# A change to a kernel

A Trainium2 kernel in raw Bass for eight cores. Each change is traced through the code before it is run; then its result is given, and at the end why.

## The inputs

The reference program's inputs, by name, type and shape, before any split over the cores:

~~~text
x: float32 [4, 128, 64, 160]
L0_conv_w1: float32 [128, 128]
L0_conv_b1: float32 [128]
L0_conv_g1: float32 [128]
L0_conv_be1: float32 [128]
L0_conv_m1: float32 [128]
L0_conv_v1: float32 [128]
L0_conv_off_w: float32 [27, 256, 3, 3]
L0_conv_off_b: float32 [27]
L0_conv_dcn_w: float32 [128, 128, 3, 3]
L0_conv_dcn_b: float32 [128]
L0_conv_g2: float32 [128]
L0_conv_be2: float32 [128]
L0_conv_m2: float32 [128]
L0_conv_v2: float32 [128]
L1_conv_kernel_td: float32 [128, 1, 9, 128]
L1_conv_kernel_dt: float32 [128, 1, 9, 128]
L1_conv_kernel_lr: float32 [128, 1, 9, 128]
L1_conv_kernel_rl: float32 [128, 1, 9, 128]
~~~

## The kernel

This version passes the check below.

~~~python
from contextlib import ExitStack
import numpy as np
import concourse.bass as bass
from concourse import mybir
F32 = mybir.dt.float32
I32 = mybir.dt.int32
U32 = mybir.dt.uint32
ALU = mybir.AluOpType
ACT = mybir.ActivationFunctionType
B, C, H, W = 4, 128, 64, 160
P = 128
CORES = 8
CORE_OF_IMAGE = (0, 2, 4, 6)
WP = W + 2
PADDED = (H + 2) * WP + 2
TAPS = 9
CORNERS = 4
PATCH = CORNERS * C
TABLE_W = W + 2
TABLE_ROWS = (H + 2) * TABLE_W
TR, TC = 4, 32
BLOCKS, JT = H // TR, W // TC
TILES = BLOCKS * JT
ROUNDS = 3 * TILES
BLOCK_ROUNDS = 3 * JT
OFFS = 3 * TAPS
KX = 3
STRIDE = 32
SLOTS = 3
GROUP_TAPS = 3
PAIRED = (0, 1)
SP = 4
SW = W + 2 * SP
COL = H + 2 * SP
V_STEPS, H_STEPS = H - 1, W - 1
CUT_FIRST, CUT_STEPS = 100, 11
EPS = 1e-5
STATS = H // 2
N_CONST = 2 * P + JT * 2 * TAPS + OFFS
assert TR * TC == P and C == P and JT * TAPS <= P
def shape_constants():
    c = np.zeros((P, N_CONST), np.float32)
    c[:, 0:P] = np.eye(P, dtype=np.float32)
    c[:, P:2 * P] = np.kron(np.eye(C // 4), np.full((4, 4), 0.25))
    p, tap = np.arange(P), np.arange(TAPS)
    at = np.zeros((P, JT, 2, TAPS), np.float32)
    at[:, :, 0, :] = (p // TC)[:, None, None] + (tap // 3 - 1)
    at[:, :, 1, :] = (p % TC)[:, None, None] + (np.arange(JT) * TC)[None, :, None] + (tap % 3 - 1)
    c[:, 2 * P:N_CONST - OFFS] = at.reshape(P, -1)
    for kx in range(KX):
        c[kx * STRIDE:kx * STRIDE + OFFS, N_CONST - OFFS:] = np.eye(OFFS, dtype=np.float32)
    return c
def feat_units(b):
    return range(0, 3) if b == 0 else range(2 * b + 1, min(2 * b + 3, H // 2))
def first_fill(b):
    return sum(len(feat_units(k)) + 2 for k in range(b))
def chunk_rows(b):
    return (0, TR + 2) if b == 0 else (b * TR + 2, b * TR + TR + 2)
def build(nc, x, xflip, table, consts, params, w1t, offw, offb, dcnw, sweepw, out):
    with ExitStack() as ctx:
        def sb(name, shape, dt=F32):
            return ctx.enter_context(nc.sbuf_tensor(name, shape, dt))
        def sem(name):
            return ctx.enter_context(nc.semaphore(name))
        cst = sb("cst", [P, N_CONST])
        ident, avg4 = cst[:, 0:P], cst[:, P:2 * P]
        pixel_yx = cst[:, 2 * P:N_CONST - OFFS].rearrange("p (j n) -> p j n", j=JT)
        sum_kx = cst[0:KX * STRIDE, N_CONST - OFFS:]
        prm = sb("prm", [P, 10])
        w1_sb = sb("w1_sb", [P, C])
        w1r = sb("w1r", [P, C])
        offw_sb = sb("offw_sb", [P, 6, KX * STRIDE])
        offb_sb = sb("offb_sb", [P, OFFS])
        dcn_sb = sb("dcn_sb", [P, TAPS, C])
        mean_w = sb("mean_w", [P, JT, C])
        bn = sb("bn", [P, 8])
        inv1, inv2, c1, c2 = (bn[:, k:k + 1] for k in (2, 3, 4, 5))
        c1n = sb("c1n", [P, 1])
        stat = sb("stat", [P, STATS, 6])
        mv = sb("mv", [P, 2])
        dev = sb("dev", [P, 4])
        norm = sb("norm", [P, 2, 2])
        img = sb("img", [P, H, W])
        shared = sb("shared", [P, max(PADDED, H * SW)])
        flip = shared[:, 0:PADDED]
        state = shared[:, 0:H * SW].rearrange("p (h w) -> p h w", w=SW)
        featx = sb("featx", [P, PADDED])
        out_cols = featx[:, 0:W * H].rearrange("p (w h) -> p w h", h=H)
        ysb = sb("ysb", [P, JT, TR, TC])
        base = sb("base", [P, JT, OFFS])
        off = sb("off", [P, JT, OFFS])
        fl_i = sb("fl_i", [P, JT, 2 * TAPS], I32)
        gt = sb("gt", [P, JT, 2 * TAPS])
        fl = sb("fl", [P, JT, 2 * TAPS])
        frac = sb("frac", [P, JT, 2 * TAPS])
        row_no = sb("row_no", [P, JT, TAPS])
        mask = sb("mask", [P, JT, TAPS])
        wa = sb("wa", [P, JT, TAPS])
        wb = sb("wb", [P, JT, TAPS])
        low = sb("low", [P, JT, 2 * TAPS])
        idx = sb("idx", [P, 2, JT, TAPS], U32)
        wts = sb("wts", [P, 2, JT, TAPS, CORNERS])
        inside = sb("inside", [P, P])
        inside_t = sb("inside_t", [P, 2, P])
        corners = sb("corners", [P, SLOTS, TAPS, PATCH])
        free_slot = (TILES - SLOTS) % SLOTS
        sweep_w = corners[:, free_slot].rearrange("p k n -> p (k n)").rearrange("p (s k o) -> p s k o", s=4, o=C)
        samp = sb("samp", [P, 3, GROUP_TAPS * P])
        dcn_mean = samp[:].rearrange("p u n -> p (u n)")[:, 0:JT * P].rearrange("p (j n) -> p j n", j=JT)
        pre = sb("pre", [P, 2, TR, TC])
        col = sb("col", [P, 2, COL])
        def bank(name):
            return ctx.enter_context(nc.psum_tensor(name, [P, 512], F32))
        turned = [bank(f"turned{u}") for u in range(3)]
        pacc = [bank(f"pacc{u}") for u in range(2)]
        pconv = [bank(f"pconv{u}") for u in range(2)]
        poff = bank("poff")
        psmall, pinside = pacc[1], poff[:, 2 * P:3 * P]
        const_in = sem("const_in")
        w1_in = sem("w1_in")
        offw_in = sem("offw_in")
        dcn_in = sem("dcn_in")
        sweep_w_in = [sem(f"sweep_w_in{s}") for s in range(4)]
        x_in = [sem(f"x_in{b}") for b in range(BLOCKS)]
        flip_in = [sem(f"flip_in{b}") for b in range(BLOCKS)]
        zeroed = sem("zeroed")
        bn_step = sem("bn_step")
        bn_root = sem("bn_root")
        stats_done = sem("stats_done")
        gn_step = sem("gn_step")
        avg_mm = sem("avg_mm")
        gn_root = sem("gn_root")
        norm_ready = sem("norm_ready")
        w1_scaled = sem("w1_scaled")
        c1_mm = sem("c1_mm")
        c1_ready = sem("c1_ready")
        dcn_scaled = sem("dcn_scaled")
        mean_mm = sem("mean_mm")
        mean_kept = sem("mean_kept")
        mean_turned = sem("mean_turned")
        mean_ready = sem("mean_ready")
        flip_ready = sem("flip_ready")
        conv_mm = sem("conv_mm")
        conv_kept = sem("conv_kept")
        off_mm = sem("off_mm")
        calc = sem("calc")
        off_ready = sem("off_ready")
        mask_ready = sem("mask_ready")
        idx_ready = sem("idx_ready")
        wts_ready = sem("wts_ready")
        inside_ready = sem("inside_ready")
        inside_mm = sem("inside_mm")
        inside_kept = sem("inside_kept")
        fetched = [[sem(f"fetched{s}_{u}") for u in range(3)] for s in range(SLOTS)]
        scaled = sem("scaled")
        blended = sem("blended")
        turn_mm = sem("turn_mm")
        samp_ready = sem("samp_ready")
        acc_mm = sem("acc_mm")
        acc_done = sem("acc_done")
        pre_ready = sem("pre_ready")
        pre_sum = sem("pre_sum")
        mid_ready = sem("mid_ready")
        pads_zero = sem("pads_zero")
        state_norm = sem("state_norm")
        row_mm = sem("row_mm")
        row_ready = sem("row_ready")
        col_mm = sem("col_mm")
        col_ready = sem("col_ready")
        col_kept = sem("col_kept")
        out_ready = sem("out_ready")
        out_saved = sem("out_saved")
        BLENDS = TAPS * (CORNERS - 1)
        FLIP_AT, FEATS_AT, HALF_AT, SUM_AT, ROWS_AT, WEIGHTS_AT, TURN_AT = 0, 0, (2, 4), 7, 8, 10, 11
        def tile_at(t):
            return divmod(t, JT)
        def pixels(image, t):
            b, j = tile_at(t)
            return image[:, b * TR:(b + 1) * TR, j * TC:(j + 1) * TC]
        def padded_rows(a, r0, r1):
            return a[:, r0 * WP:r1 * WP].rearrange("p (r w) -> p r w", w=WP)[:, :, 1:1 + W]
        def feat_bank(b, n):
            return turned[n] if b == 0 else pconv[n % 2]
        cuts = [*range(W, 16, -16), 16, 4, 0]
        stores = [(lo, hi) for hi, lo in zip(cuts, cuts[1:])]
        def row_of(sweep, t):
            return t + 1 if sweep == 0 else H - 2 - t
        def row_part(n, part):
            cut = CUT_FIRST - SP * (n % CUT_STEPS)
            return (0, cut) if part == 0 else (cut, W)
        def parts_needed(n, part):
            return 2 * n if part or n % CUT_STEPS == 0 else 2 * n - 1
        def col_of(sweep, t):
            return t + 1 if sweep == 2 else W - 2 - t
        norm_rows = [(0, 2), (2, 4), *((r, r + 4) for r in range(4, H, 4))]
        norm_waits = {1: 1, 2: 2, 4: 3, 8: len(norm_rows)}
        block = ctx.enter_context(nc.Block())
        @block.sync
        def _(sp):
            for b in range(BLOCKS):
                sp.dma_start(img[:, b * TR:(b + 1) * TR, :], x[:, b * TR:(b + 1) * TR, :]).then_inc(x_in[b], 16)
                if b == 0:
                    sp.dma_start(cst[:], consts).then_inc(const_in, 16)
                    sp.dma_start(prm[:], params).then_inc(const_in, 16)
                    sp.dma_start(offb_sb[:], offb.partition_broadcast(P)).then_inc(const_in, 16)
            sp.dma_start(w1_sb[:], w1t).then_inc(w1_in, 16)
            for b in range(BLOCKS):
                r0, r1 = chunk_rows(b)
                end = PADDED if b == BLOCKS - 1 else r1 * WP
                sp.dma_start(flip[:, r0 * WP:end], xflip[:, r0 * WP:end]).then_inc(flip_in[b], 16)
                if b == 0:
                    sp.dma_start(offw_sb[:], offw).then_inc(offw_in, 16)
                if b == 1:
                    sp.dma_start(dcn_sb[:], dcnw).then_inc(dcn_in, 16)
            sp.wait_ge(turn_mm, 3 * (TILES - SLOTS + 1))
            sp.wait_ge(fetched[(TILES - 1) % SLOTS][2], 16 * GROUP_TAPS * ((TILES - 1) // SLOTS + 1))
            for s in range(4):
                sp.dma_start(sweep_w[:, s], sweepw[:, s]).then_inc(sweep_w_in[s], 16)
            for n, (lo, hi) in enumerate(stores):
                sp.wait_ge(out_ready, W - lo)
                sp.dma_start(out[:, lo:hi, :], out_cols[:, lo:hi, :]).then_inc(out_saved, 16)
            sp.wait_ge(out_saved, 16 * len(stores))
        @block.gpsimd
        def _(pool):
            pool.memset(featx[:], 0.0).then_inc(zeroed, 1)
            for t in range(TILES):
                b, j = tile_at(t)
                s = t % SLOTS
                if j == 0:
                    pool.wait_ge(idx_ready, b + 1)
                for k in range(TAPS):
                    u = k // GROUP_TAPS
                    if t >= SLOTS and k % GROUP_TAPS == 0:
                        pool.wait_ge(turn_mm, 3 * (t - SLOTS) + u + 1)
                    pool.indirect_dma_start(
                        out=corners[:, s, k, :], out_offset=None, in_=table,
                        in_offset=bass.IndirectOffsetOnAxis(ap=idx[:, b % 2, j, k:k + 1], axis=0)).then_inc(fetched[s][u], 16)
            pool.wait_ge(conv_mm, first_fill(BLOCKS))
            pool.memset(state[:, :, 0:SP], 0.0).then_inc(pads_zero, 1)
            pool.memset(state[:, :, SP + W:SW], 0.0).then_inc(pads_zero, 1)
            pool.wait_ge(mid_ready, TILES)
            for n in range(W):
                w = W - 1 - n
                pool.wait_ge(col_ready, H_STEPS + 1 + n)
                pool.tensor_tensor(out_cols[:, w, :], img[:, :, w], col[:, (H_STEPS + n) % 2, SP:SP + H], ALU.add).then_inc(out_ready, 1)
        @block.tensor
        def _(pe):
            def group_average(n):
                for k in range(2):
                    pe.wait_ge(gn_step, 5 * n + 1 + 2 * k)
                    src = mv[:, 0:1] if k == 0 else dev[:, 1:2]
                    pe.matmul(psmall[:, k:k + 1], avg4, src, start=True, stop=True).then_inc(avg_mm, 1)
            def feats(b):
                n = first_fill(b)
                for i, unit in enumerate(feat_units(b)):
                    if b:
                        pe.wait_ge(conv_kept, n + i - 1)
                    pe.matmul(feat_bank(b, n + i)[:, 0:2 * W], w1r[:], img[:, 2 * unit:2 * unit + 2, :].rearrange("p r w -> p (r w)"),
                              start=True, stop=True).then_inc(conv_mm, 1)
            def offset_half(b, i, sources=(0, 1)):
                n = first_fill(b) + len(feat_units(b)) + i
                if 0 in sources:
                    pe.wait_ge(flip_ready, b + 1)
                if 1 in sources:
                    pe.wait_ge(conv_kept, n - i)
                for k in range(6):
                    if k // 3 in sources:
                        src = (flip, featx)[k // 3]
                        at = (b * TR + 2 * i + k % 3) * WP
                        mm = pe.matmul(pconv[n % 2][0:KX * STRIDE, 0:2 * WP], offw_sb[:, k, :], src[:, at:at + 2 * WP],
                                       start=(k == 0), stop=(k == 5))
                if 1 in sources:
                    mm.then_inc(conv_mm, 1)
            def keep_clock_up(n):
                for _ in range(n):
                    pe.matmul(poff[:, 0:2 * P], ident, cst[:, 0:2 * P], start=True, stop=True)
            def offsets(b):
                pe.wait_ge(conv_kept, first_fill(b + 1))
                if b:
                    pe.wait_ge(inside_kept, b)
                for j in range(JT):
                    mm = pe.matmul(poff[:, j * OFFS:(j + 1) * OFFS], ysb[0:KX * STRIDE, j].rearrange("p r c -> p (r c)"),
                                   sum_kx, start=True, stop=True)
                mm.then_inc(off_mm, 1)
            def turn_inside(b):
                pe.wait_ge(inside_ready, b + 1)
                pe.transpose(pinside, inside[:], ident).then_inc(inside_mm, 1)
            def turn(t, u):
                pe.wait_ge(blended, BLENDS * t + 9 * (u + 1))
                if t:
                    pe.wait_ge(samp_ready, 3 * (t - 1) + u + 1)
                elif u < 2:
                    pe.wait_ge(mean_ready, 2)
                for k in range(GROUP_TAPS):
                    mm = pe.transpose(turned[u][:, k * P:(k + 1) * P], corners[:, t % SLOTS, GROUP_TAPS * u + k, 0:C], ident)
                mm.then_inc(turn_mm, 1)
            def product(t, u):
                b, j = tile_at(t)
                acc = pacc[t % 2][:, 0:P]
                if u == 0:
                    if t >= 2:
                        pe.wait_ge(pre_ready, t - 1)
                    if j == 0:
                        pe.wait_ge(inside_kept, b + 1)
                    pe.matmul(acc, mean_w[:, j, :], inside_t[:, b % 2, :], start=True, stop=False)
                pe.wait_ge(samp_ready, 3 * t + u + 1)
                for k in range(GROUP_TAPS):
                    mm = pe.matmul(acc, dcn_sb[:, GROUP_TAPS * u + k, :], samp[:, u, k * P:(k + 1) * P],
                                   start=False, stop=(u == 2 and k == GROUP_TAPS - 1))
                mm.then_inc(acc_mm, 1)
            pe.wait_ge(const_in, 48)
            pe.wait_ge(x_in[BLOCKS - 8], 16)
            keep_clock_up(10)
            group_average(0)
            pe.wait_ge(norm_ready, 1)
            pe.wait_ge(w1_in, 16)
            pe.matmul(psmall[:, 2:3], w1_sb[:], norm[:, 0, 1:2], start=True, stop=True).then_inc(c1_mm, 1)
            pe.wait_ge(w1_scaled, 1)
            feats(0)
            pe.wait_ge(offw_in, 16)
            for source in range(2):
                for i in range(2):
                    offset_half(0, i, (source,))
            offsets(0)
            pe.wait_ge(dcn_in, 16)
            for k in range(TAPS):
                mm = pe.matmul(psmall[:, 4 + k:5 + k], dcn_sb[:, k, :], norm[:, 0, 1:2], start=True, stop=True)
            mm.then_inc(mean_mm, 1)
            pe.wait_ge(mean_kept, 1 + JT)
            for j in range(JT):
                mm = pe.transpose(turned[j // 4][:, (j % 4) * P:(j % 4 + 1) * P], dcn_mean[:, j, :], ident)
            mm.then_inc(mean_turned, 1)
            pe.wait_ge(dcn_scaled, 1)
            turn_inside(0)
            for g in range(ROUNDS + 2):
                b, at = divmod(g, BLOCK_ROUNDS)
                if g >= 2:
                    product(*divmod(g - 2, 3))
                if b + 1 < BLOCKS:
                    if at == FEATS_AT:
                        feats(b + 1)
                    if at in HALF_AT:
                        offset_half(b + 1, HALF_AT.index(at))
                    if at == SUM_AT:
                        offsets(b + 1)
                    if at == TURN_AT:
                        turn_inside(b + 1)
                if g < ROUNDS:
                    turn(*divmod(g, 3))
            keep_clock_up(4)
            group_average(1)
            keep_clock_up(2)
            pe.wait_ge(pads_zero, 2)
            pe.wait_ge(state_norm, 1)
            for sweep in range(2):
                pe.wait_ge(sweep_w_in[sweep], 16)
                for t in range(V_STEPS):
                    n = sweep * V_STEPS + t
                    prev = row_of(sweep, t - 1)
                    for part in range(2):
                        lo, hi = row_part(n, part)
                        if n:
                            pe.wait_ge(row_ready, parts_needed(n, part))
                        for k in range(TAPS):
                            for half in (slice(0, C // 2), slice(C // 2, C)):
                                mm = pe.matmul(turned[part][half, 0:hi - lo], sweep_w[:, sweep, k, half],
                                               state[:, prev, lo + k:hi + k], start=(k == 0), stop=(k == TAPS - 1))
                        mm.then_inc(row_mm, 1)
            for sweep in range(2, 4):
                pe.wait_ge(sweep_w_in[sweep], 16)
                for t in range(H_STEPS):
                    n = (sweep - 2) * H_STEPS + t
                    pe.wait_ge(col_ready, n + 1)
                    for k in range(TAPS):
                        for half in (slice(0, C // 2), slice(C // 2, C)):
                            mm = pe.matmul(turned[n % 2][half, 0:H], sweep_w[:, sweep, k, half], col[:, n % 2, k:k + H],
                                           start=(k == 0), stop=(k == TAPS - 1))
                    mm.then_inc(col_mm, 1)
                    pe.matmul(pacc[0][0:C // 2, 0:P], ident[:, 0:C // 2], ident, start=True, stop=True)
        @block.scalar
        def _(act):
            def root(n):
                act.wait_ge(gn_step, 5 * n + 4)
                act.activation(dev[:, 3:4], dev[:, 2:3], ACT.Sqrt).then_inc(gn_root, 1)
            def normalize_flip(b):
                r0, r1 = chunk_rows(b)
                rows = padded_rows(flip, max(r0, 1), min(r1, H + 1))
                act.wait_ge(flip_in[b], 16)
                act.activation(rows, rows, ACT.Identity, bias=norm[:, 0, 1:2], scale=norm[:, 0, 0:1]).then_inc(flip_ready, 1)
            def keep_feats(b):
                n = first_fill(b)
                for i, unit in enumerate(feat_units(b)):
                    act.wait_ge(conv_mm, n + i + 1)
                    act.activation(padded_rows(featx, 2 * unit + 1, 2 * unit + 3),
                                   feat_bank(b, n + i)[:, 0:2 * W].rearrange("p (r w) -> p r w", w=W),
                                   ACT.Identity, bias=c1n[:], scale=inv1).then_inc(conv_kept, 1)
            def keep_half(b, i):
                n = first_fill(b) + len(feat_units(b)) + i
                if b:
                    act.wait_ge(off_mm, b)
                act.wait_ge(conv_mm, n + 1)
                for kx in range(KX):
                    part = slice(kx * STRIDE, (kx + 1) * STRIDE)
                    rows = pconv[n % 2][part, 0:2 * WP].rearrange("p (r w) -> p r w", w=WP)[:, :, kx:kx + W]
                    op = act.copy(ysb[part, :, 2 * i:2 * i + 2, :].rearrange("p j r c -> p r j c"),
                                  rows.rearrange("p r (j c) -> p r j c", c=TC))
                op.then_inc(conv_kept, 1)
            def masks(b):
                act.wait_ge(off_ready, b + 1)
                if b:
                    act.wait_ge(inside_ready, b)
                act.activation(mask[:], off[:, :, 2 * TAPS:OFFS], ACT.Sigmoid).then_inc(mask_ready, 1)
            def keep_inside(b):
                act.wait_ge(inside_mm, b + 1)
                act.copy(inside_t[:, b % 2, :], pinside).then_inc(inside_kept, 1)
            def scale_corner(t, u):
                b, j = tile_at(t)
                s = t % SLOTS
                if j == 0 and u == 0:
                    act.wait_ge(wts_ready, b + 1)
                act.wait_ge(fetched[s][u], 16 * GROUP_TAPS * (t // SLOTS + 1))
                for k in range(GROUP_TAPS * u, GROUP_TAPS * (u + 1)):
                    for c in range(2 if u in PAIRED else 1):
                        corner = corners[:, s, k, c * C:(c + 1) * C]
                        op = act.activation(corner, corner, ACT.Copy, scale=wts[:, b % 2, j, k, c:c + 1])
                op.then_inc(scaled, 1)
            def keep_samples(t, u):
                act.wait_ge(turn_mm, 3 * t + u + 1)
                if t:
                    act.wait_ge(acc_mm, 3 * (t - 1) + u + 1)
                act.copy(samp[:, u], turned[u][:, 0:GROUP_TAPS * P]).then_inc(samp_ready, 1)
            def batch_norm(t):
                act.wait_ge(acc_mm, 3 * t + 3)
                if t >= 2:
                    act.wait_ge(mid_ready, t - 1)
                act.activation(pre[:, t % 2].rearrange("p r w -> p (r w)"), pacc[t % 2][:, 0:P],
                               ACT.Identity, bias=c2, scale=inv2).then_inc(pre_ready, 1)
            act.wait_ge(bn_step, 1)
            act.activation(bn[:, 6:8], bn[:, 0:2], ACT.Sqrt).then_inc(bn_root, 1)
            root(0)
            act.wait_ge(norm_ready, 1)
            act.wait_ge(zeroed, 2)
            normalize_flip(0)
            act.wait_ge(c1_ready, 1)
            keep_feats(0)
            keep_half(0, 0)
            keep_half(0, 1)
            masks(0)
            act.wait_ge(mean_turned, 1)
            for u in range(2):
                n = min(4, JT - 4 * u)
                act.copy(mean_w[:, 4 * u:4 * u + n, :].rearrange("p j o -> p (j o)"), turned[u][:, 0:n * P]).then_inc(mean_ready, 1)
            keep_inside(0)
            scale_corner(0, 0)
            scale_corner(0, 1)
            for g in range(ROUNDS + 3):
                b, at = divmod(g, BLOCK_ROUNDS)
                if 1 <= g <= ROUNDS:
                    keep_samples(*divmod(g - 1, 3))
                if g % 3 == 2 and g >= 5:
                    batch_norm(g // 3 - 1)
                if b + 1 < BLOCKS:
                    if at == FLIP_AT:
                        normalize_flip(b + 1)
                    if at == FEATS_AT + 1:
                        keep_feats(b + 1)
                    for i in range(2):
                        if at == HALF_AT[i] + 2:
                            keep_half(b + 1, i)
                    if at == ROWS_AT + 1:
                        masks(b + 1)
                    if at == TURN_AT + 2:
                        keep_inside(b + 1)
                if g + 2 < ROUNDS:
                    scale_corner(*divmod(g + 2, 3))
            root(1)
            act.wait_ge(norm_ready, 2)
            for r0, r1 in norm_rows:
                act.activation(state[:, r0:r1, SP:SP + W], img[:, r0:r1, :], ACT.Identity,
                               bias=norm[:, 1, 1:2], scale=norm[:, 1, 0:1]).then_inc(state_norm, 1)
            for t in range(H_STEPS):
                act.wait_ge(col_ready, t + 2)
                act.copy(state[:, :, SP + col_of(2, t)], col[:, (t + 1) % 2, SP:SP + H]).then_inc(col_kept, 1)
        @block.vector
        def _(dve):
            def group_norm(n):
                s0 = 5 * n
                dve.wait_ge(stats_done, STATS * (n + 1))
                dve.bn_aggr(mv[:], stat[:].rearrange("p n s -> p (n s)")).then_inc(gn_step, 1)
                dve.wait_ge(gn_step, s0 + 1)
                dve.wait_ge(avg_mm, 2 * n + 1)
                dve.tensor_tensor(dev[:, 0:1], mv[:, 0:1], psmall[:, 0:1], ALU.subtract).then_inc(gn_step, 1)
                dve.wait_ge(gn_step, s0 + 2)
                dve.scalar_tensor_tensor(out=dev[:, 1:2], in0=dev[:, 0:1], scalar=dev[:, 0:1], in1=mv[:, 1:2],
                                         op0=ALU.mult, op1=ALU.add).then_inc(gn_step, 1)
                dve.wait_ge(avg_mm, 2 * n + 2)
                dve.tensor_scalar(dev[:, 2:3], psmall[:, 1:2], EPS, None, ALU.add).then_inc(gn_step, 1)
                dve.wait_ge(gn_root, n + 1)
                dve.reciprocal(norm[:, n, 0:1], dev[:, 3:4]).then_inc(gn_step, 1)
                dve.wait_ge(gn_step, s0 + 5)
                dve.scalar_tensor_tensor(out=norm[:, n, 1:2], in0=psmall[:, 0:1], scalar=-1.0, in1=norm[:, n, 0:1],
                                         op0=ALU.mult, op1=ALU.mult).then_inc(norm_ready, 1)
            links = [0]
            def link(op):
                links[0] += 1
                op.then_inc(calc, 1)
                dve.wait_ge(calc, links[0])
            ys, xs = slice(0, TAPS), slice(TAPS, 2 * TAPS)
            def row_numbers(b):
                y0 = float(b * TR)
                dve.wait_ge(off_mm, b + 1)
                link(dve.tensor_tensor(off[:], poff[:, 0:JT * OFFS].rearrange("p (j n) -> p j n", j=JT), base[:], ALU.add))
                dve.tensor_scalar(off[:, :, ys], off[:, :, ys], -1.0 - y0, H - y0, ALU.max, ALU.min)
                dve.tensor_scalar(off[:, :, xs], off[:, :, xs], -1.0, float(W), ALU.max, ALU.min).then_inc(off_ready, 1)
                dve.wait_ge(off_ready, b + 1)
                at = off[:, :, 0:2 * TAPS]
                link(dve.tensor_copy(fl_i[:], at))
                link(dve.tensor_copy(fl[:], fl_i[:]))
                link(dve.tensor_tensor(gt[:], fl[:], at, ALU.is_gt))
                link(dve.tensor_tensor(fl[:], fl[:], gt[:], ALU.subtract))
                dve.tensor_tensor(frac[:], at, fl[:], ALU.subtract)
                link(dve.scalar_tensor_tensor(out=row_no[:], in0=fl[:, :, ys], scalar=float(TABLE_W), in1=fl[:, :, xs],
                                              op0=ALU.mult, op1=ALU.add))
                dve.tensor_scalar(idx[:, b % 2], row_no[:], float((b * TR + 1) * TABLE_W + 1), None, ALU.add).then_inc(idx_ready, 1)
            def patch_weights(b):
                dve.wait_ge(mask_ready, b + 1)
                w = wts[:, b % 2]
                fy, fx = frac[:, :, ys], frac[:, :, xs]
                link(dve.tensor_tensor(wa[:], fx, mask[:], ALU.mult))
                link(dve.tensor_tensor(wb[:], mask[:], wa[:], ALU.subtract))
                dve.tensor_tensor(w[:, :, :, 3], fy, wa[:], ALU.mult)
                link(dve.tensor_tensor(w[:, :, :, 1], fy, wb[:], ALU.mult))
                dve.tensor_tensor(w[:, :, :, 2], wa[:], w[:, :, :, 3], ALU.subtract)
                dve.tensor_tensor(w[:, :, :, 0], wb[:], w[:, :, :, 1], ALU.subtract).then_inc(wts_ready, 1)
            def inside_weights(b):
                y0 = float(b * TR)
                if b:
                    dve.wait_ge(inside_mm, b)
                dve.tensor_scalar(low[:, :, ys], off[:, :, ys], -1.0, H - y0, ALU.mult, ALU.add)
                link(dve.tensor_scalar(low[:, :, xs], off[:, :, xs], -1.0, float(W), ALU.mult, ALU.add))
                dve.scalar_tensor_tensor(out=gt[:, :, ys], in0=off[:, :, ys], scalar=1.0 + y0, in1=low[:, :, ys], op0=ALU.add, op1=ALU.min)
                link(dve.scalar_tensor_tensor(out=gt[:, :, xs], in0=off[:, :, xs], scalar=1.0, in1=low[:, :, xs], op0=ALU.add, op1=ALU.min))
                link(dve.scalar_tensor_tensor(out=low[:, :, ys], in0=gt[:, :, ys], scalar=1.0, in1=mask[:], op0=ALU.min, op1=ALU.mult))
                dve.scalar_tensor_tensor(out=inside[:, 0:JT * TAPS].rearrange("p (j k) -> p j k", j=JT), in0=gt[:, :, xs], scalar=1.0,
                                         in1=low[:, :, ys], op0=ALU.min, op1=ALU.mult).then_inc(inside_ready, 1)
            def blend(t, u):
                b, j = tile_at(t)
                dve.wait_ge(scaled, 3 * t + u + 1)
                if u in PAIRED:
                    taps = corners[:, t % SLOTS, GROUP_TAPS * u:GROUP_TAPS * (u + 1), :]
                    dve.tensor_tensor(taps[:, :, 0:C], taps[:, :, 0:C], taps[:, :, C:2 * C], ALU.add).then_inc(blended, GROUP_TAPS)
                for c in range(2 if u in PAIRED else 1, CORNERS):
                    for k in range(GROUP_TAPS):
                        if c > 1:
                            dve.wait_ge(blended, BLENDS * t + 9 * u + 3 * (c - 2) + k + 1)
                        tap = corners[:, t % SLOTS, GROUP_TAPS * u + k, :]
                        dve.scalar_tensor_tensor(out=tap[:, 0:C], in0=tap[:, c * C:(c + 1) * C],
                                                 scalar=wts[:, b % 2, j, GROUP_TAPS * u + k, c:c + 1], in1=tap[:, 0:C],
                                                 op0=ALU.mult, op1=ALU.add).then_inc(blended, 1)
            def finish_tile(t):
                rows = padded_rows(featx, tile_at(t)[0] * TR + 1, tile_at(t)[0] * TR + 1 + TR)
                cols = slice(tile_at(t)[1] * TC, (tile_at(t)[1] + 1) * TC)
                dve.wait_ge(pre_ready, t + 1)
                dve.tensor_tensor(pre[:, t % 2], pre[:, t % 2], rows[:, :, cols], ALU.add).then_inc(pre_sum, 1)
                dve.wait_ge(pre_sum, t + 1)
                dve.scalar_tensor_tensor(out=pixels(img, t), in0=pre[:, t % 2], scalar=0.0, in1=pixels(img, t),
                                         op0=ALU.max, op1=ALU.add).then_inc(mid_ready, 1)
            def block_stats(b):
                for i in range(2):
                    n = 2 * b + i
                    dve.bn_stats(stat[:, n, :], img[:, 2 * n:2 * n + 2, :].rearrange("p r w -> p (r w)")).then_inc(stats_done, 1)
            dve.memset(inside[:], 0.0)
            dve.memset(dcn_mean[:], 0.0)
            dve.memset(col[:], 0.0).then_inc(zeroed, 1)
            dve.wait_ge(const_in, 48)
            pr = prm[:].rearrange("p (l v) -> p l v", v=5)
            dve.tensor_scalar(bn[:, 0:2], pr[:, :, 4], EPS, None, ALU.add).then_inc(bn_step, 1)
            dve.wait_ge(bn_root, 1)
            dve.reciprocal(bn[:, 0:2], bn[:, 6:8]).then_inc(bn_step, 1)
            dve.wait_ge(bn_step, 2)
            dve.tensor_tensor(bn[:, 2:4], bn[:, 0:2], pr[:, :, 1], ALU.mult)
            dve.tensor_tensor(bn[:, 6:8], pr[:, :, 0], pr[:, :, 3], ALU.subtract).then_inc(bn_step, 1)
            dve.wait_ge(bn_step, 3)
            for l in range(2):
                dve.scalar_tensor_tensor(out=bn[:, 4 + l:5 + l], in0=bn[:, 6 + l:7 + l], scalar=bn[:, 2 + l:3 + l],
                                         in1=pr[:, l, 2:3], op0=ALU.mult, op1=ALU.add).then_inc(bn_step, 1)
            dve.tensor_copy(base[:], offb_sb[:].unsqueeze(1).to_broadcast([P, JT, OFFS])).then_inc(bn_step, 1)
            dve.wait_ge(bn_step, 6)
            dve.tensor_tensor(base[:, :, 0:2 * TAPS], base[:, :, 0:2 * TAPS], pixel_yx, ALU.add).then_inc(bn_step, 1)
            dve.wait_ge(bn_step, 7)
            for b in range(BLOCKS):
                dve.wait_ge(x_in[b], 16)
                block_stats(b)
            group_norm(0)
            dve.wait_ge(norm_ready, 1)
            dve.wait_ge(w1_in, 16)
            dve.tensor_scalar(w1r[:], w1_sb[:], norm[:, 0, 0:1], None, ALU.mult).then_inc(w1_scaled, 1)
            dve.wait_ge(c1_mm, 1)
            dve.scalar_tensor_tensor(out=c1n[:], in0=psmall[:, 2:3], scalar=inv1, in1=c1, op0=ALU.mult, op1=ALU.add).then_inc(c1_ready, 1)
            row_numbers(0)
            patch_weights(0)
            inside_weights(0)
            dve.wait_ge(mean_mm, 1)
            dve.tensor_scalar(dcn_sb[:], dcn_sb[:], norm[:, 0, 0:1], None, ALU.mult).then_inc(dcn_scaled, 1)
            dve.tensor_copy(mean_w[:, 0, 0:TAPS], psmall[:, 4:4 + TAPS]).then_inc(mean_kept, 1)
            dve.wait_ge(mean_kept, 1)
            for j in range(JT):
                dve.tensor_copy(dcn_mean[:, j, j * TAPS:(j + 1) * TAPS], mean_w[:, 0, 0:TAPS]).then_inc(mean_kept, 1)
            for g in range(ROUNDS + 4):
                b, at = divmod(g, BLOCK_ROUNDS)
                if g % 3 == 0 and g >= 6:
                    finish_tile(g // 3 - 2)
                if b + 1 < BLOCKS:
                    if at == ROWS_AT:
                        row_numbers(b + 1)
                    if at == WEIGHTS_AT:
                        patch_weights(b + 1)
                        inside_weights(b + 1)
                if b and at == 4:
                    dve.wait_ge(mid_ready, JT * b)
                    block_stats(b - 1)
                if g < ROUNDS:
                    blend(*divmod(g, 3))
            dve.wait_ge(mid_ready, TILES)
            block_stats(BLOCKS - 1)
            group_norm(1)
            for sweep in range(2):
                for t in range(V_STEPS):
                    n = sweep * V_STEPS + t
                    if sweep == 0 and row_of(sweep, t) in norm_waits:
                        dve.wait_ge(state_norm, norm_waits[row_of(sweep, t)])
                    for part in range(2):
                        lo, hi = row_part(n, part)
                        row = state[:, row_of(sweep, t), SP + lo:SP + hi]
                        dve.wait_ge(row_mm, 2 * n + part + 1)
                        dve.scalar_tensor_tensor(out=row, in0=turned[part][:, 0:hi - lo], scalar=0.0, in1=row,
                                                 op0=ALU.max, op1=ALU.add).then_inc(row_ready, 1)
            dve.wait_ge(row_ready, 4 * V_STEPS)
            dve.tensor_copy(col[:, 0, SP:SP + H], state[:, :, SP]).then_inc(col_ready, 1)
            for sweep in range(2, 4):
                for t in range(H_STEPS):
                    n = (sweep - 2) * H_STEPS + t
                    dve.wait_ge(col_mm, n + 1)
                    if sweep == 2 and t >= 2:
                        dve.wait_ge(col_kept, t - 1)
                    if sweep == 3:
                        if t == 0:
                            dve.wait_ge(col_kept, H_STEPS)
                        else:
                            dve.wait_ge(out_ready, t)
                    dve.scalar_tensor_tensor(out=col[:, (n + 1) % 2, SP:SP + H], in0=turned[n % 2][:, 0:H], scalar=0.0,
                                             in1=state[:, :, SP + col_of(sweep, t)], op0=ALU.max, op1=ALU.add).then_inc(col_ready, 1)
def patches(image):
    full = np.zeros((H + 3, W + 3, C), np.float32)
    full[1:1 + H, 1:1 + W] = image.transpose(1, 2, 0)
    rows = [full[dy:dy + H + 2, dx:dx + W + 2] for dx in range(2) for dy in range(2)]
    return np.concatenate(rows, -1).reshape(TABLE_ROWS, PATCH)
def kernel(x, L0_conv_w1, L0_conv_b1, L0_conv_g1, L0_conv_be1, L0_conv_m1, L0_conv_v1, L0_conv_off_w, L0_conv_off_b,
           L0_conv_dcn_w, L0_conv_dcn_b, L0_conv_g2, L0_conv_be2, L0_conv_m2, L0_conv_v2, L1_conv_kernel_td,
           L1_conv_kernel_dt, L1_conv_kernel_lr, L1_conv_kernel_rl):
    import concourse.bacc as bacc
    from concourse.bass_utils import run_bass_kernel_spmd
    order = np.concatenate([np.arange(0, 2 * TAPS, 2), np.arange(1, 2 * TAPS, 2), np.arange(2 * TAPS, OFFS)])
    offw = np.zeros((C, 2, 3, KX, STRIDE), np.float32)
    offw[..., :OFFS] = np.asarray(L0_conv_off_w)[order].reshape(OFFS, 2, C, 3, KX).transpose(2, 1, 3, 4, 0)
    weights = {
        "params": np.stack([np.asarray(a) for a in (
            L0_conv_b1, L0_conv_g1, L0_conv_be1, L0_conv_m1, L0_conv_v1,
            L0_conv_dcn_b, L0_conv_g2, L0_conv_be2, L0_conv_m2, L0_conv_v2)], 1),
        "w1t": np.asarray(L0_conv_w1).T,
        "offw": offw.reshape(C, 6, KX * STRIDE),
        "offb": np.asarray(L0_conv_off_b)[order],
        "dcnw": np.asarray(L0_conv_dcn_w).reshape(C, C, TAPS).transpose(1, 2, 0),
        "sweepw": np.stack([np.asarray(a)[:, 0].transpose(2, 1, 0) for a in (
            L1_conv_kernel_td, L1_conv_kernel_dt, L1_conv_kernel_lr, L1_conv_kernel_rl)], 1),
    }
    weights = {f"in_{k}": np.ascontiguousarray(a) for k, a in weights.items()}
    consts = {"in_consts": shape_constants()}
    x = np.asarray(x)
    images = []
    for im in range(B):
        flipped = x[im, :, :, ::-1]
        padded = np.zeros((C, PADDED), np.float32)
        padded[:, :(H + 2) * WP].reshape(C, H + 2, WP)[:, 1:1 + H, 1:1 + W] = flipped
        images.append({"in_x": np.ascontiguousarray(x[im]), "in_xflip": padded, "in_table": patches(flipped)})
    used = [{**images[im], **consts, **weights} for im in range(B)]
    spare = {k: consts.get(k, np.zeros_like(a)) for k, a in used[0].items()}
    in_maps = [used[CORE_OF_IMAGE.index(c)] if c in CORE_OF_IMAGE else spare for c in range(CORES)]
    nc = bacc.Bacc("TRN2", target_bir_lowering=False, num_devices=CORES)
    def given(name):
        a = used[0][f"in_{name}"]
        return nc.dram_tensor(f"in_{name}", a.shape, mybir.dt.from_np(a.dtype), kind="ExternalInput").ap()
    args = [given(n) for n in ("x", "xflip", "table", "consts", "params", "w1t", "offw", "offb", "dcnw", "sweepw")]
    out = nc.dram_tensor("out_0", (C, W, H), F32, kind="ExternalOutput").ap()
    build(nc, *args, out)
    r = run_bass_kernel_spmd(nc, in_maps, core_ids=list(range(CORES)))
    return np.stack([np.asarray(r.results[c]["out_0"]).transpose(0, 2, 1) for c in CORE_OF_IMAGE])
~~~

## The check

Each version is built for the chip and then run in the instruction-level simulator with its race detector on. The run must end, and the outputs must be finite and agree with the reference within bounds. A version can fail by a data race, a semaphore race, a deadlock, NaN or inf, wrong values, a read of memory that it has not written, or a refusal by the build. The simulator fills memory that was never written with NaN and refuses most reads of bytes that still belong to an earlier tile.

## Change 1, to the kernel above

~~~diff
--- before.py
+++ after.py
@@ -36,7 +36,8 @@
 CUT_FIRST, CUT_STEPS = 100, 11
 EPS = 1e-5
 STATS = H // 2
-N_CONST = 2 * P + JT * 2 * TAPS + OFFS
+N_CONST = 2 * P + JT * 2 * TAPS + OFFS + 1
+SPARE_ROWS, SPARE_AT = 8, 1 << 18
 assert TR * TC == P and C == P and JT * TAPS <= P
 def shape_constants():
     c = np.zeros((P, N_CONST), np.float32)
@@ -46,9 +47,9 @@
     at = np.zeros((P, JT, 2, TAPS), np.float32)
     at[:, :, 0, :] = (p // TC)[:, None, None] + (tap // 3 - 1)
     at[:, :, 1, :] = (p % TC)[:, None, None] + (np.arange(JT) * TC)[None, :, None] + (tap % 3 - 1)
-    c[:, 2 * P:N_CONST - OFFS] = at.reshape(P, -1)
+    c[:, 2 * P:N_CONST - OFFS - 1] = at.reshape(P, -1)
     for kx in range(KX):
-        c[kx * STRIDE:kx * STRIDE + OFFS, N_CONST - OFFS:] = np.eye(OFFS, dtype=np.float32)
+        c[kx * STRIDE:kx * STRIDE + OFFS, N_CONST - OFFS - 1:N_CONST - 1] = np.eye(OFFS, dtype=np.float32)
     return c
 def feat_units(b):
     return range(0, 3) if b == 0 else range(2 * b + 1, min(2 * b + 3, H // 2))
@@ -64,8 +65,9 @@
             return ctx.enter_context(nc.semaphore(name))
         cst = sb("cst", [P, N_CONST])
         ident, avg4 = cst[:, 0:P], cst[:, P:2 * P]
-        pixel_yx = cst[:, 2 * P:N_CONST - OFFS].rearrange("p (j n) -> p j n", j=JT)
-        sum_kx = cst[0:KX * STRIDE, N_CONST - OFFS:]
+        pixel_yx = cst[:, 2 * P:N_CONST - OFFS - 1].rearrange("p (j n) -> p j n", j=JT)
+        sum_kx = cst[0:KX * STRIDE, N_CONST - OFFS - 1:N_CONST - 1]
+        table_at = cst[:, N_CONST - 1:]
         prm = sb("prm", [P, 10])
         w1_sb = sb("w1_sb", [P, C])
         w1r = sb("w1r", [P, C])
@@ -124,6 +126,7 @@
         x_in = [sem(f"x_in{b}") for b in range(BLOCKS)]
         flip_in = [sem(f"flip_in{b}") for b in range(BLOCKS)]
         zeroed = sem("zeroed")
+        slots_zero = sem("slots_zero")
         bn_step = sem("bn_step")
         bn_root = sem("bn_root")
         stats_done = sem("stats_done")
@@ -223,6 +226,8 @@
         @block.gpsimd
         def _(pool):
             pool.memset(featx[:], 0.0).then_inc(zeroed, 1)
+            pool.memset(corners[:], 0.0).then_inc(slots_zero, 1)
+            pool.wait_ge(slots_zero, 1)
             for t in range(TILES):
                 b, j = tile_at(t)
                 s = t % SLOTS
@@ -234,7 +239,8 @@
                         pool.wait_ge(turn_mm, 3 * (t - SLOTS) + u + 1)
                     pool.indirect_dma_start(
                         out=corners[:, s, k, :], out_offset=None, in_=table,
-                        in_offset=bass.IndirectOffsetOnAxis(ap=idx[:, b % 2, j, k:k + 1], axis=0)).then_inc(fetched[s][u], 16)
+                        in_offset=bass.IndirectOffsetOnAxis(ap=idx[:, b % 2, j, k:k + 1], axis=0),
+                        bounds_check=TABLE_ROWS - 1, oob_is_err=False).then_inc(fetched[s][u], 16)
             pool.wait_ge(conv_mm, first_fill(BLOCKS))
             pool.memset(state[:, :, 0:SP], 0.0).then_inc(pads_zero, 1)
             pool.memset(state[:, :, SP + W:SW], 0.0).then_inc(pads_zero, 1)
@@ -521,7 +527,7 @@
                 dve.tensor_tensor(frac[:], at, fl[:], ALU.subtract)
                 link(dve.scalar_tensor_tensor(out=row_no[:], in0=fl[:, :, ys], scalar=float(TABLE_W), in1=fl[:, :, xs],
                                               op0=ALU.mult, op1=ALU.add))
-                dve.tensor_scalar(idx[:, b % 2], row_no[:], float((b * TR + 1) * TABLE_W + 1), None, ALU.add).then_inc(idx_ready, 1)
+                dve.tensor_scalar(idx[:, b % 2], row_no[:], table_at, float((b * TR + 1) * TABLE_W + 1), ALU.add, ALU.add).then_inc(idx_ready, 1)
             def patch_weights(b):
                 dve.wait_ge(mask_ready, b + 1)
                 w = wts[:, b % 2]
@@ -684,7 +690,10 @@
         padded[:, :(H + 2) * WP].reshape(C, H + 2, WP)[:, 1:1 + H, 1:1 + W] = flipped
         images.append({"in_x": np.ascontiguousarray(x[im]), "in_xflip": padded, "in_table": patches(flipped)})
     used = [{**images[im], **consts, **weights} for im in range(B)]
-    spare = {k: consts.get(k, np.zeros_like(a)) for k, a in used[0].items()}
+    spare_consts = shape_constants()
+    spare_consts[:, -1] = np.where(np.arange(P) % SPARE_ROWS == 0, 0, SPARE_AT)
+    consts_of_spare = {"in_consts": spare_consts}
+    spare = {k: consts_of_spare.get(k, np.zeros_like(a)) for k, a in used[0].items()}
     in_maps = [used[CORE_OF_IMAGE.index(c)] if c in CORE_OF_IMAGE else spare for c in range(CORES)]
     nc = bacc.Bacc("TRN2", target_bir_lowering=False, num_devices=CORES)
     def given(name):
~~~

### Trace

1. Hunks in order.
 - `N_CONST` gains one column. `SPARE_ROWS, SPARE_AT = 8, 1 << 18` are new.
 - `shape_constants` moves its slice ends by one. The last column stays at the zero of `np.zeros`.
 - `pixel_yx` and `sum_kx` move their ends, and `table_at = cst[:, N_CONST - 1:]` is a new view.
 - `slots_zero` is a new semaphore.
 - Pool gets a memset of all of `corners`, an increment of `slots_zero` and a wait on it.
 - Each gather gets `bounds_check=TABLE_ROWS - 1, oob_is_err=False`.
 - The `idx` write on VectorE gains `table_at` as first scalar, and both operations are add.
 - On the host, spare cores get a constants array whose last column is 0 on every eighth partition and 262144 elsewhere.

2. Column arithmetic. `N_CONST` is 256 + 5*18 + 27 + 1 = 374.
 - `pixel_yx` is columns 256 to 346, which is 90 = 5*18, so the rearrange with j=5 gives n=18. The host writes `at.reshape(P, -1)` of 90 columns into `2 * P:N_CONST - OFFS - 1`, the same range.
 - `sum_kx` is columns 346 to 373, 27 wide, and the host eye goes to the same 27.
 - `table_at` is column 373, shape [128, 1].
 - No other text slices from the end of `cst`: `keep_clock_up` uses 0:256. The views agree with the host.

3. Space. The tensors in bytes per partition:
 - cst 1496, prm 40, w1_sb and w1r 1024, offw 2304, offb 108, dcn 4608, mean_w 2560: 12140.
 - bn to norm 844: 12984. img 40960: 53944. shared 10752*4 = 43008: 96952. featx 42776: 139728.
 - ysb 2560, base and off 1080, fl_i, gt, fl, frac 1440, four of 180 make 720, low 360, idx 360, wts 1440: 147688.
 - inside 512, inside_t 1024, corners 3*9*512*4 = 55296, samp 4608, pre 1024, col 576: 210728.
 
 Against about 208 KiB this leaves about 2,100 bytes before any rounding. The growth is 4 bytes, 1492 to 1496; rounded to 32, both are 1504. It fits on either count. The semaphore list is near a hundred, below the 256 on the core, of which some are reserved.

4. Pool memset against the gathers. `pool.memset(corners[:], 0.0).then_inc(slots_zero, 1)` is followed by `pool.wait_ge(slots_zero, 1)`, and only then come the gathers that write `corners[:, s, k, :]`. Could a gather's write overtake the memset, since issue order proves nothing? The increment sits on the memset itself, and the Trainium skill's GPSIMD page says completion of a write means that data has landed in SBUF. The wait precedes trip t=0, k=0, so the write-after-write is ordered for all 720 gathers.

5. Other users of `corners`.
 - ScalarE `scale_corner(0, 0)` waits for `fetched[s][u]` at 16*3*1 = 48, reached only by gathers issued after the wait. VectorE `blend` waits on `scaled`, and TensorE on `blended`. All lie downstream of the memset.
 - `sweep_w`, an alias of slot 77 % 3 = 2, is written by sync DMAs after `turn_mm` reaches 3*78 = 234 and after the last fetch, much later.
 - No other tensor aliases `corners`.

6. Does the new wait form a cycle? The memset waits for nothing, and neither does the featx memset before it. `zeroed` gets its Pool increment before the new instruction, so ScalarE's `wait_ge(zeroed, 2)` is unaffected. `slots_zero` has one increment and one waiter with value 1, so no other increment can meet it. The cost is delay only.

7. The `idx` instruction: `dve.tensor_scalar(idx[:, b % 2], row_no[:], table_at, float(...), ALU.add, ALU.add)`. Is a [P, 1] scalar next to an immediate legal? The Trainium skill's scalar-operand page allows an SBUF pointer scalar at its own dtype and says an immediate is fp32 whatever the other scalar's dtype is. Input and scalar both start at partition 0, so no quadrant question arises. `tensor_scalar` with a pointer already appears for `w1r`; two float scalars appear for the clips.

 Who writes column 373? The DMA `sp.dma_start(cst[:], consts)` covers the whole width, and VectorE has done `wait_ge(const_in, 48)` long before `row_numbers(0)`. 48 is the total of the three DMAs, so all have landed. `row_no` is protected by the preceding `link`. Order of the old indices is untouched.

8. Values on image cores. `table_at` is 0, so idx = row_no + 0 + (b*4+1)*162+1. For b=0 and y=-1, x=-1: row_no is -163, the constant 163, idx 0. For y=H, x=W at b=15: fl is 64-60=4, row_no = 648+160 = 808, constant 61*162+1 = 9883, sum 10691. All are below 2^24, hence exact.

9. Does the bounds check drop a wanted row? `TABLE_ROWS` is 66*162 = 10692, so the bound is 10691, the largest index found in step 8. If the bound is the last legal index, nothing is dropped. If it were exclusive, only the far corner at index 10691 would be skipped, and a skipped row would leave stale slot data weighted by the mask. The Trainium skill does not say which; the spelling `TABLE_ROWS - 1` fits the inclusive meaning. Reaching that corner needs y clipped at H and x at W for one tap, which is also rare.

10. Spare cores. Partition 1: idx = 262144 plus a small row, above 10691, so the row is skipped. The first trip then reads zeros from the memset instead of unwritten bytes, including `taps[:, :, C:2 * C]` and corners 2 and 3. On reuse (t=3, slot 0) partition 1 holds its earlier blend, 0*w + 0 = 0, and stays 0. Partition 0 reads a zero table. Byte offset 262144*2048 = 2^29 stays within 32 bits. Params are zero and EPS guards the roots, as with the former spare maps. No NaN source appears.

11. Does a gather with skipped rows still give its 16? The Trainium skill says all 16 engines post on SWDGE whatever the transfer shape; it says nothing of skipped rows. `fetched` on spare cores depends on that. With `oob_is_err=False` the skip is a declared mode, so a hang is a small remaining risk. How the builder holds the bound across 720 calls is not printed.

12. Weighing: slices, legality, ordering and values close; no certain fault is met. The riskiest new access is the spare cores' read of slot rows that no gather filled, closed by `pool.memset(corners[:], 0.0)` with `pool.wait_ge(slots_zero, 1)`. Residual doubt lies in the bound's meaning and the skipped rows' completion. The forecast is a pass.

Verdict before the run: it passes the check (chance of passing: 87 in 100).

### Result

The version passed the check. It also gave the right result on a Trainium2 chip.

## Why change 1 passed

A near version produced NaN or inf:

~~~text
NonfiniteError: corners has 14336 nan elements, 87.5%
~~~

From that version to this one:

~~~diff
--- before.py
+++ after.py
@@ -127,4 +127,5 @@
         flip_in = [sem(f"flip_in{b}") for b in range(BLOCKS)]
         zeroed = sem("zeroed")
+        slots_zero = sem("slots_zero")
         bn_step = sem("bn_step")
         bn_root = sem("bn_root")
@@ -226,4 +227,6 @@
         def _(pool):
             pool.memset(featx[:], 0.0).then_inc(zeroed, 1)
+            pool.memset(corners[:], 0.0).then_inc(slots_zero, 1)
+            pool.wait_ge(slots_zero, 1)
             for t in range(TILES):
                 b, j = tile_at(t)
~~~

The danger lies on the spare cores. There the host puts `SPARE_AT`, 262144, in the `table_at` column except on each eighth partition, and VectorE adds that column to every index. With `bounds_check=TABLE_ROWS - 1, oob_is_err=False`, an index above 10691 moves no row. On 112 of 128 partitions no gather ever fills `corners`.

`scale_corner` still reads all 128 partitions, because `fetched` counts completions and not rows.

The line that keeps this right is `pool.memset(corners[:], 0.0).then_inc(slots_zero, 1)`. The wait on `slots_zero` before the first gather keeps the zeros from landing on top of fetched rows.

The near version lacks the semaphore, the memset and the wait, and its message counts exactly this: 14336 is 112 * 128, and 87.5% of 128 * 128. So the failing read is likely the one-corner view `corners[:, s, k, c * C:(c + 1) * C]`, on a spare core; the message names neither instruction nor core.

The rule comes from the check's statement: memory never written holds NaN. On image cores `table_at` is 0, and the largest index, 10691, equals the bound.

The spare outputs are dropped, since only `CORE_OF_IMAGE` is stacked, so stale rows there should not alter the result on a chip (near version: not run on one).

The trace in hindsight. The forecast was right. Steps 4 and 10 decided it: the memset finishes before any gather, and it supplies the zeros that skipped rows leave in place. Step 9 guessed that the bound is inclusive, and the pass does not show that, because no run shows a tap reaching index 10691. Step 11's doubt is settled for these runs: the simulator run ended and the chip gave the right result, so gathers with skipped rows still let their waiters go.

To carry over. When a change lets a gather skip rows, check that every partition it may skip is written before the first read, and that this write is waited for before the first gather.
